# A change to a kernel

A Trainium2 kernel in raw Bass. Each change is traced through the code before it is run; then its result is given, and at the end why.

## The inputs

From the reference program:

~~~python
kernel_name = 'mk_rec_standalone_d1_rec_r8_23d28b'
_drawn_inputs = setup_inputs
def setup_inputs(seed: int=0):
    np.random.seed(seed)
    _w = jnp.asarray
    def _rec_inputs():
        import jax
        import jax.numpy as jnp
        _rk = jax.random.key(seed)
        r_inputs = -0.000611745 + 1.00059 * jax.random.normal(jax.random.fold_in(_rk, 1), (2048, 39, 16), jnp.float32)
        return r_inputs
    r_inputs = _rec_inputs()
    def _L0_rec_setup():
        import jax, jax.numpy as jnp
        import numpy as np
        B, M, K = (512, 39, 16)
        CIN_LAYERS = [128, 128, 128]
        key = jax.random.key(seed)
        ks = jax.random.split(key, 8)
        inputs = jax.random.normal(ks[0], (B, M, K), jnp.float32)
        params = {}
        h = M
        for i, f in enumerate(CIN_LAYERS):
            params[f'W{i}'] = jax.random.normal(ks[1 + 2 * i], (h * M, f), jnp.float32) * 0.05
            params[f'b{i}'] = jnp.zeros((f,), jnp.float32)
            h = f // 2
        out_size = sum((f // 2 for f in CIN_LAYERS))
        params['W_lin'] = jax.random.normal(ks[7], (out_size, 1), jnp.float32) * 0.05
        return {'inputs': inputs, **params}
    _L0_rec_all = _L0_rec_setup()
    _L0_rec_in = {k: v for k, v in _L0_rec_all.items() if k in ('W0', 'b0', 'W1', 'b1', 'W2', 'b2', 'W_lin')}
    del _L0_rec_all
    return {'r_inputs': r_inputs, 'L0_rec_W0': _L0_rec_in['W0'], 'L0_rec_b0': _L0_rec_in['b0'], 'L0_rec_W1': _L0_rec_in['W1'], 'L0_rec_b1': _L0_rec_in['b1'], 'L0_rec_W2': _L0_rec_in['W2'], 'L0_rec_b2': _L0_rec_in['b2'], 'L0_rec_W_lin': _L0_rec_in['W_lin']}
def setup_inputs(seed=0):
    import zlib
    import numpy as np
    out = dict(_drawn_inputs(seed))
    spreads = {'L0_rec_b0': (0.0, 0.1), 'L0_rec_b1': (0.0, 0.1), 'L0_rec_b2': (0.0, 0.458)}
    factors = {}
    for name, (base, spread) in spreads.items():
        noise = np.random.default_rng([zlib.crc32(name.encode()), seed]).standard_normal(out[name].shape)
        drawn = base * np.exp(spread * noise) if base else spread * noise
        out[name] = jnp.asarray(drawn.astype(out[name].dtype))
    for name, factor in factors.items():
        out[name] = (out[name] * factor).astype(out[name].dtype)
    return out
~~~

## The kernel

This version passes the check below.

~~~python
from contextlib import ExitStack
import concourse.bass as bass
from concourse import mybir
F32 = mybir.dt.float32
ALU = mybir.AluOpType
ACT = mybir.ActivationFunctionType
P = 128
QUAD = 32
BANK = 512
def cin_kernel(nc, x, w0, w0_mirror, w1, w2, b0, b1, b2, w_lin, out, dims):
    BATCH, M, K, F = dims
    HALF = F // 2
    NBLK = x.shape[0]
    NB = x.shape[2]
    BB = NB // K
    D = (M + 1) // 2
    DPC = P // M
    C0 = (D - 2) // DPC
    IC = M - QUAD
    ROWS0 = [DPC * M + (IC if c < 2 else 0) for c in range(C0)]
    QPT = P // QUAD
    T = M // QPT
    T2, T1 = T, T + 1
    CHUNKS = [(0, t) for t in range(T)] + [(0, T2)] + [(1, t) for t in range(T)] + [(0, T1)]
    CH = len(CHUNKS)
    ORDER = [CH - 1] + list(range(CH - 1))
    RUNS = [(0, 1), (1, 1), (2, 2), (4, 2), (6, 2), (8, 2), (10, 1), (11, 1), (12, 2), (14, 2), (16, 2), (18, 2)]
    RUN_OF = [n for n, (_, w) in enumerate(RUNS) for _ in range(w)]
    NR = len(RUNS)
    X0_GROUPS = [(0, 1), (1, 2), (2, 4), (4, C0)]
    XB_GROUPS = [(0, 1), (1, 3), (3, 5), (5, T)]
    NH = NB // BANK
    RING = 10
    U = 2
    assert NH == 2 and 2 * CH % RING == 0 and NBLK % U == 0 and HALF == 2 * QUAD and M == QPT * T + 3
    assert D == DPC * C0 + 2 and DPC * M + IC <= P
    STEPS = NBLK // U
    ROT_LOADS = [DPC + 1, DPC + 1, DPC, DPC]
    BC_T1, BC_T2 = len(XB_GROUPS), len(XB_GROUPS) + 1
    BC_LOADS = [QPT] * len(XB_GROUPS) + [1, 2]
    SMALL = 7
    TAIL_RUNS, TAIL = 8, 12
    LAST = NBLK - 1
    assert BATCH == P // QUAD * BANK
    with ExitStack() as ctx:
        def sb(name, shape):
            return ctx.enter_context(nc.sbuf_tensor(name, shape, F32))
        def ps(name, shape):
            return ctx.enter_context(nc.psum_tensor(name, shape, F32))
        def sem(name):
            return ctx.enter_context(nc.semaphore(name))
        w0_sb = sb("w0_sb", [P, C0 + 1, F])
        w1_sb = sb("w1_sb", [P, CH, F])
        w2_sb = sb("w2_sb", [P, CH, HALF])
        bias = sb("bias", [P, 3])
        wl_col = sb("wl_col", [P, 2])
        ones = sb("ones", [P, QUAD])
        x_rep = sb("x_rep", [P, NB])
        x_rot = sb("x_rot", [P, C0, NB])
        x_seed = sb("x_seed", [P, NB])
        x_rep_s = sb("x_rep_s", [P, BANK])
        x_rot_s = sb("x_rot_s", [P, BANK])
        x_bc = sb("x_bc", [P, U, T + 2, NB])
        prev = [[sb(f"prev{l}{a}", [P, NB]) for a in range(2)] for l in (1, 2)]
        prod = sb("prod", [P, RING, NB])
        w0m_sb = prod[:, RING - 1, 0:(C0 + 1) * F].rearrange("p (c f) -> p c f", f=F)
        res01 = [sb("res01", [P, NB]), x_seed]
        res2 = sb("res2", [P, BANK])
        sum01 = sb("sum01", [P, BB])
        sum2 = sb("sum2", [P, BB])
        pool = sb("pool", [P, BATCH])
        left2 = sb("left2", [P, NB])
        y_sb = x_seed[:, 0:BANK]
        acc0 = ps("acc0", [P, NH, BANK])
        acc1 = ps("acc1", [P, NH, BANK])
        acc2 = ps("acc2", [P, U, BANK])
        acc_y = ps("acc_y", [P, BANK])
        w0_loaded = sem("w0_loaded")
        w0_cleared = sem("w0_cleared")
        w0_ready = sem("w0_ready")
        w1_loaded = sem("w1_loaded")
        w2_loaded = sem("w2_loaded")
        small_loaded = sem("small_loaded")
        ones_ready = sem("ones_ready")
        split_loaded = sem("split_loaded")
        pairs_asked = sem("pairs_asked")
        rep_loaded = sem("rep_loaded")
        seed_cleared = sem("seed_cleared")
        seed_loaded = sem("seed_loaded")
        seed_spread = sem("seed_spread")
        rot_loaded = [sem(f"rot_loaded{g}") for g in range(len(X0_GROUPS))]
        bc_loaded = [[sem(f"bc_loaded{u}{g}") for g in range(len(XB_GROUPS) + 2)]
                     for u in range(U)]
        prod0_ready = sem("prod0_ready")
        prod_ready = sem("prod_ready")
        chunk_used = sem("chunk_used")
        split_used = sem("split_used")
        left_asked = sem("left_asked")
        acc0_full = sem("acc0_full")
        acc2_full = sem("acc2_full")
        prev_ready = [sem(f"prev{l}_ready") for l in (1, 2)]
        res01_ready = sem("res01_ready")
        res2_ready = sem("res2_ready")
        res2_cleared = sem("res2_cleared")
        sum01_ready = sem("sum01_ready")
        sum2_ready = sem("sum2_ready")
        pooled01 = sem("pooled01")
        pooled2 = sem("pooled2")
        y_ready = sem("y_ready")
        y_copied = sem("y_copied")
        y_stored = sem("y_stored")
        block = ctx.enter_context(nc.Block())
        @block.sync
        def _(sp):
            def rows_of(i, first, ap, col=0):
                base = x[i, first:first + 1, col:NB]
                return bass.AP(tensor=base.tensor, offset=base.offset, ap=ap)
            def load_split(i):
                for h in range(NH):
                    rows = slice(HALF * h, HALF * h + HALF)
                    src = rows_of(i, IC, [[NB, QUAD], [0, 2], [1, BANK]], BANK * h)
                    sp.dma_start(x_rep_s[rows, :], src).then_inc(split_loaded, 16)
                    src = rows_of(i, IC + D - 2, [[NB, QUAD], [NB, 2], [1, BANK]], BANK * h)
                    sp.dma_start(x_rot_s[rows, :], src).then_inc(split_loaded, 16)
            def load_pairs(i):
                for r, n in ((0, 48), (48, 48), (96, ROWS0[0] - 96)):
                    sp.dma_start(x_rep[r:r + n, :], x[i, r % M:r % M + n, :]).then_inc(rep_loaded, 16)
                for g, (c0, c1) in enumerate(X0_GROUPS):
                    for d in range(DPC):
                        src = rows_of(i, DPC * c0 + d, [[NB, M], [DPC * NB, c1 - c0], [1, NB]])
                        sp.dma_start(x_rot[M * d:M * d + M, c0:c1, :], src).then_inc(rot_loaded[g], 16)
                    if g < 2:
                        src = x[i, D - 2 + g:D - 2 + g + IC, :]
                        sp.dma_start(x_rot[DPC * M:DPC * M + IC, g, :], src).then_inc(rot_loaded[g], 16)
            def load_bc(i, u):
                for g, (t0, t1) in enumerate(XB_GROUPS):
                    for q in range(QPT):
                        src = rows_of(i, QPT * t0 + q, [[0, QUAD], [QPT * NB, t1 - t0], [1, NB]])
                        sp.dma_start(x_bc[QUAD * q:QUAD * q + QUAD, u, t0:t1, :], src).then_inc(bc_loaded[u][g], 16)
                for q in range(2):
                    src = rows_of(i, QPT * T + q, [[0, HALF], [1, NB]])
                    sp.dma_start(x_bc[HALF * q:HALF * q + HALF, u, T2, :], src).then_inc(bc_loaded[u][BC_T2], 16)
                src = rows_of(i, M - 1, [[0, P], [1, NB]])
                sp.dma_start(x_bc[:, u, T1, :], src).then_inc(bc_loaded[u][BC_T1], 16)
            load_split(0)
            load_pairs(0)
            sp.dma_start(w1_sb[:], w1).then_inc(w1_loaded, 16)
            sp.dma_start(w2_sb[:], w2).then_inc(w2_loaded, 16)
            sp.wait_ge(split_used, 1)
            sp.wait_ge(acc0_full, 1)
            load_split(1)
            load_pairs(1)
            load_bc(1, 1)
            sp.wait_ge(split_used, 2)
            load_split(2)
            sp.wait_ge(acc0_full, 2)
            load_pairs(2)
            sp.wait_ge(prod_ready, 2 * NR)
            load_bc(2, 0)
            sp.wait_ge(split_used, 3)
            load_split(3)
            sp.wait_ge(acc0_full, 3)
            load_pairs(3)
            sp.wait_ge(prod_ready, 4 * NR)
            load_bc(3, 1)
            with sp.Fori(1, STEPS - 1) as j:
                for u in range(U):
                    i = j * U + u
                    sp.wait_ge(split_used, i + 2)
                    load_split(i + 2)
                    sp.wait_ge(acc0_full, i + 2)
                    sp.sem_inc(pairs_asked, 1)
                    load_pairs(i + 2)
                    sp.wait_ge(prod_ready, i * (2 * NR) + 2 * NR)
                    load_bc(i + 2, u)
            sp.wait_ge(y_copied, 1)
            y_rows = x_seed[0:P - QUAD + 1:QUAD, 0:BANK]
            sp.dma_start(out, y_rows).then_inc(y_stored, 16)
            sp.wait_ge(y_stored, 16)
        @block.vector
        def _(dve):
            def seed(t):
                rows = ((0, HALF, T), (HALF, P, T + 1)) if t == T2 else ((0, P, T + 2 if t == T1 else t),)
                for r0, r1, row in rows:
                    nc.vector.stream_shuffle(x_bc[r0:r1, 0, t, :], x_seed[r0:r1, :],
                                             [row] * QUAD).then_inc(seed_spread, 1)
            def product_split(i):
                dve.wait_ge(split_loaded, i * (32 * NH) + 32 * NH)
                nc.vector.tensor_tensor(x_rot_s[:], x_rot_s[:], x_rep_s[:], ALU.mult).then_inc(prod0_ready, 1)
            def products0(i, seeds=()):
                dve.wait_ge(rep_loaded, i * (16 * 3) + 16 * 3)
                for g, (c0, c1) in enumerate(X0_GROUPS):
                    dve.wait_ge(rot_loaded[g], i * (16 * ROT_LOADS[g]) + 16 * ROT_LOADS[g])
                    for c in range(c0, c1):
                        r = x_rot[0:ROWS0[c], c, :]
                        nc.vector.tensor_tensor(r, r, x_rep[0:ROWS0[c], :], ALU.mult).then_inc(prod0_ready, 1)
                        if c < len(seeds):
                            seed(seeds[c])
            def product(layer, n, u, phase=0):
                pos, w = RUNS[n]
                a, t = CHUNKS[ORDER[pos]]
                s = (phase + pos) % RING
                old, new = prev[layer - 1][a], x_bc[:, u, t, :]
                if layer == 2 and t == T1:
                    k = slice(HALF * u, HALF * u + HALF)
                    mul = nc.vector.tensor_tensor(left2[k, :], old[k, :], new[k, :], ALU.mult)
                elif w == 2:
                    twice = old[:].rearrange("p (o n) -> p o n", o=1).to_broadcast([P, w, NB])
                    mul = nc.vector.tensor_tensor(prod[:, s:s + w, :], twice, x_bc[:, u, t:t + w, :], ALU.mult)
                elif t == T1:
                    for h in range(NH):
                        k, cols = slice(HALF * h, HALF * h + HALF), slice(BANK * h, BANK * h + BANK)
                        mul = nc.vector.tensor_tensor(prod[k, s, cols], old[k, cols], new[k, cols], ALU.mult)
                else:
                    mul = nc.vector.tensor_tensor(prod[:, s, :], old[:], new, ALU.mult)
                mul.then_inc(prod_ready, 1)
            def products1_seeded():
                spread = {0: 1, 1: 2, 2: 4, 3: 6, 4: 8, 5: 10, 6: 12}
                late = {2: (6,), 3: (7, 8), 4: (T2,)}
                for n, (pos, w) in enumerate(RUNS):
                    if n in spread:
                        dve.wait_ge(seed_spread, spread[n])
                    if pos in (0, 11):
                        dve.wait_ge(prev_ready[0], 1 if pos == 0 else 2)
                    dve.wait_ge(chunk_used, pos + w)
                    product(1, n, 0)
                    for t in late.get(n, ()):
                        seed(t)
            def products1(i, u, loads, first, phase=0):
                group = {t0: g for g, (t0, _) in enumerate(XB_GROUPS)}
                group[T1], group[T2] = BC_T1, BC_T2
                for n, (pos, w) in enumerate(RUNS):
                    a, t = CHUNKS[ORDER[pos]]
                    if a == 0 and t in group:
                        dve.wait_ge(bc_loaded[u][group[t]], loads * (16 * BC_LOADS[group[t]]))
                    if pos in (0, 11):
                        dve.wait_ge(prev_ready[0], i * 2 + (1 if pos == 0 else 2))
                    dve.wait_ge(chunk_used, first + pos + w)
                    product(1, n, u, phase)
            def products2(i, u, first, part=range(NR)):
                for n in part:
                    pos, w = RUNS[n]
                    if pos in (0, 11):
                        dve.wait_ge(prev_ready[1], i * 2 + (1 if pos == 0 else 2))
                    if pos > 0:
                        dve.wait_ge(chunk_used, first + pos + w)
                    product(2, n, u)
            def channel_sum(total, res):
                return nc.vector.tensor_reduce(total[:], res[:].rearrange("p (k b) -> p b k", b=BB),
                                               mybir.AxisListType.X, ALU.add)
            def channel_sum01(i, a):
                dve.wait_ge(res01_ready, i * 2 + 3)
                dve.wait_ge(pooled01, i + 1)
                channel_sum(sum01, res01[a]).then_inc(sum01_ready, 1)
                dve.wait_ge(sum01_ready, i + 3)
                nc.vector.tensor_scalar(pool[:, bass.ds(i * BB, BB)], sum01[:], wl_col[:, 0:1], None,
                                        ALU.mult).then_inc(pooled01, 1)
            def channel_sum2(i):
                dve.wait_ge(res2_ready, i + 3)
                dve.wait_ge(pooled2, i + 1)
                channel_sum(sum2, res2).then_inc(sum2_ready, 1)
                dve.wait_ge(sum2_ready, i + 2)
                dve.wait_ge(pooled01, i + 2)
                column = pool[:, bass.ds(i * BB, BB)]
                nc.vector.scalar_tensor_tensor(column, sum2[:], wl_col[:, 1:2], column, ALU.mult,
                                               ALU.add).then_inc(pooled2, 1)
            nc.vector.memset(ones[:], 1.0).then_inc(ones_ready, 1)
            nc.vector.memset(res2[:], 0.0).then_inc(res2_cleared, 1)
            dve.sem_inc(sum01_ready, 2)
            dve.sem_inc(sum2_ready, 1)
            dve.sem_inc(pooled01, 1)
            dve.sem_inc(pooled2, 1)
            dve.wait_ge(w0_loaded, 32)
            nc.vector.memset(w0m_sb[0:M, 0, :], 0.0).then_inc(w0_cleared, 1)
            dve.wait_ge(w0_cleared, 1)
            nc.vector.tensor_tensor(w0_sb[:], w0_sb[:], w0m_sb, ALU.add).then_inc(w0_ready, 1)
            product_split(0)
            dve.wait_ge(seed_loaded, 16 * 2 * QPT)
            products0(0, [T1, 0, 1, 2, 3])
            seed(4)
            seed(5)
            products1_seeded()
            product_split(1)
            products0(1)
            products2(0, 0, CH)
            product_split(2)
            products1(1, 1, 1, 2 * CH)
            products0(2)
            dve.wait_ge(small_loaded, 16 * SMALL)
            channel_sum01(0, 0)
            products2(1, 1, 3 * CH)
            with dve.Fori(1, STEPS - 1) as j:
                for u in range(U):
                    i = j * U + u
                    product_split(i + 1)
                    products1(i, u, j + u, i * (2 * CH))
                    channel_sum2(i - 2)
                    products0(i + 1)
                    channel_sum01(i - 1, 1 - u)
                    products2(i, u, i * (2 * CH) + CH)
            n = (LAST - 1) * (2 * CH)
            product_split(LAST)
            products1(LAST - 1, 0, STEPS - 1, n)
            channel_sum2(LAST - 3)
            products0(LAST)
            channel_sum01(LAST - 2, 1)
            products2(LAST - 1, 0, n + CH, range(TAIL_RUNS))
            products1(LAST, 1, STEPS, n + CH + TAIL, TAIL)
            channel_sum2(LAST - 2)
            products2(LAST - 1, 0, n + 2 * CH, range(TAIL_RUNS, NR))
            channel_sum01(LAST - 1, 0)
            products2(LAST, 1, n + 3 * CH)
            channel_sum2(LAST - 1)
            channel_sum01(LAST, 1)
            channel_sum2(LAST)
            dve.wait_ge(y_ready, 1)
            nc.vector.tensor_copy(y_sb, acc_y[:]).then_inc(y_copied, 1)
        @block.gpsimd
        def _(pool):
            nc.gpsimd.memset(x_seed[:], 0.0).then_inc(seed_cleared, 1)
        @block.tensor
        def _(pe):
            def split(acc, w, rhs, start, stop):
                for h in range(NH):
                    k = slice(HALF * h, HALF * h + HALF)
                    for o in range(2):
                        f = slice(HALF * o, HALF * o + HALF)
                        mm = nc.tensor.matmul(acc[f, h, :], w[k, f], rhs[h], start=start, stop=stop)
                return mm
            def full(acc, w, rhs, start, stop):
                for h in range(NH):
                    mm = nc.tensor.matmul(acc[:, h, :], w, rhs[:, BANK * h:BANK * h + BANK], start=start, stop=stop)
                return mm
            def keep_warm(n):
                for _ in range(n):
                    nc.tensor.matmul(acc_y[:], res2[:, 0:P], res2[:], start=True, stop=True)
            def layer0_split(i):
                pe.wait_ge(prod0_ready, i * (C0 + 1) + 1)
                pe.sem_inc(left_asked, 1)
                split(acc0, w0_sb[:, C0, :], [x_rot_s[0:HALF, :], x_rot_s[HALF:P, :]],
                      True, False).then_inc(split_used, 1)
            def layer0(i):
                for c in range(C0):
                    pe.wait_ge(prod0_ready, i * (C0 + 1) + c + 2)
                    k = ROWS0[c]
                    mm = full(acc0, w0_sb[0:k, c, :], x_rot[0:k, c, :], False, c == C0 - 1)
                mm.then_inc(acc0_full, 1)
            def layer1(i, runs, phase=0, ahead=True):
                pe.wait_ge(res01_ready, i * 2 + 1)
                for pos, c in enumerate(ORDER):
                    pe.wait_ge(prod_ready, runs + RUN_OF[pos] + 1)
                    s = (phase + pos) % RING
                    if pos == 0:
                        pe.sem_inc(left_asked, 1)
                        split(acc1, w1_sb[:, c, :], [prod[0:HALF, s, 0:BANK], prod[HALF:P, s, BANK:NB]],
                              True, False).then_inc(chunk_used, 1)
                        if ahead:
                            pe.wait_ge(res01_ready, i * 2 + 2)
                            layer0_split(i + 1)
                    else:
                        full(acc1, w1_sb[:, c, :], prod[:, s, :], False, pos == CH - 1).then_inc(chunk_used, 1)
            def layer2(i, u, runs, part=range(1, CH)):
                if part[0] == 1:
                    pe.wait_ge(res2_ready, i + 1)
                for pos in part:
                    pe.wait_ge(prod_ready, runs + RUN_OF[pos] + 1)
                    for h in range(NH):
                        mm = nc.tensor.matmul(acc2[HALF * h:HALF * h + HALF, u, :], w2_sb[:, ORDER[pos], :],
                                              prod[:, pos % RING, BANK * h:BANK * h + BANK],
                                              start=(pos == 1), stop=False)
                    mm.then_inc(chunk_used, 2 if pos == 1 else 1)
            def layer2_left(blocks=range(U)):
                for u in blocks:
                    k = slice(HALF * u, HALF * u + HALF)
                    for h in range(NH):
                        mm = nc.tensor.matmul(acc2[HALF * h:HALF * h + HALF, u, :], w2_sb[k, CH - 1, :],
                                              left2[k, BANK * h:BANK * h + BANK], start=False, stop=True)
                mm.then_inc(acc2_full, 1)
            pe.sem_inc(chunk_used, RING)
            pe.wait_ge(res2_cleared, 1)
            keep_warm(5)
            pe.wait_ge(w0_ready, 1)
            layer0_split(0)
            layer0(0)
            keep_warm(4)
            pe.wait_ge(w1_loaded, 16)
            layer1(0, 0, ahead=False)
            pe.wait_ge(res01_ready, 2)
            layer0_split(1)
            layer0(1)
            pe.wait_ge(w2_loaded, 16)
            layer2(0, 0, NR)
            layer1(1, 2 * NR)
            layer0(2)
            layer2(1, 1, 3 * NR)
            layer2_left()
            with pe.Fori(1, STEPS - 1) as j:
                for u in range(U):
                    i = j * U + u
                    layer1(i, i * (2 * NR))
                    layer0(i + 1)
                    layer2(i, u, i * (2 * NR) + NR)
                layer2_left()
            n = (LAST - 1) * (2 * NR)
            layer1(LAST - 1, n)
            layer0(LAST)
            layer2(LAST - 1, 0, n + NR, range(1, TAIL))
            layer1(LAST, n + NR + TAIL_RUNS, TAIL, ahead=False)
            layer2(LAST - 1, 0, n + 2 * NR, range(TAIL, CH))
            layer2_left([0])
            layer2(LAST, 1, n + 3 * NR)
            layer2_left([1])
            pe.wait_ge(ones_ready, 1)
            pe.wait_ge(pooled2, 1 + NBLK)
            for q in range(P // QUAD):
                mm = nc.tensor.matmul(acc_y[QUAD * q:QUAD * q + QUAD, :], ones[:],
                                      pool[:, BANK * q:BANK * q + BANK], start=True, stop=True)
            mm.then_inc(y_ready, 1)
        @block.scalar
        def _(act):
            def spread(dst, acc, layer):
                src = acc[HALF:P, :, :].rearrange("p h n -> p (h n)")
                for g in range(2):
                    op = nc.scalar.activation(dst[0][HALF * g:HALF * g + HALF, :], src, ACT.Relu,
                                              bias=bias[HALF:P, layer:layer + 1])
                op.then_inc(prev_ready[layer], 1)
                for q in range(QPT):
                    h = HALF + QUAD * ((q + 1) % 2)
                    op = nc.scalar.activation(dst[1][QUAD * q:QUAD * q + QUAD, :],
                                              acc[h:h + QUAD, :, :].rearrange("p h n -> p (h n)"), ACT.Relu,
                                              bias=bias[h:h + QUAD, layer:layer + 1])
                op.then_inc(prev_ready[layer], 1)
            def keep01(acc, layer, a):
                nc.scalar.activation(res01[a][HALF * layer:HALF * layer + HALF, :],
                                     acc[0:HALF, :, :].rearrange("p h n -> p (h n)"), ACT.Relu,
                                     bias=bias[0:HALF, layer:layer + 1]).then_inc(res01_ready, 1)
            def evacuate0(i, a):
                act.wait_ge(acc0_full, i + 1)
                spread(prev[0], acc0, 0)
                act.wait_ge(sum01_ready, i + 1)
                keep01(acc0, 0, a)
            def evacuate1(i, a, used):
                act.wait_ge(chunk_used, used + RING)
                spread(prev[1], acc1, 1)
                keep01(acc1, 1, a)
            def evacuate2(i, u, full):
                act.wait_ge(acc2_full, full)
                act.wait_ge(sum2_ready, i + 1)
                nc.scalar.activation(res2[:], acc2[:, u, :], ACT.Relu, bias=bias[:, 2:3]).then_inc(res2_ready, 1)
            act.dma_start(w0_sb[:], w0).then_inc(w0_loaded, 16)
            act.dma_start(w0m_sb, w0_mirror).then_inc(w0_loaded, 16)
            act.wait_ge(seed_cleared, 1)
            for q in range(QPT):
                base = x[0, q:q + 1, :]
                rows = bass.AP(tensor=base.tensor, offset=base.offset, ap=[[QPT * NB, T], [1, NB]])
                act.dma_start(x_seed[QUAD * q:QUAD * q + T, :], rows).then_inc(seed_loaded, 16)
                act.dma_start(x_seed[QUAD * q + T:QUAD * q + T + 3, :], x[0, QPT * T:M, :]).then_inc(seed_loaded, 16)
            act.dma_start(bias[:, 0:1], b0).then_inc(small_loaded, 16)
            act.dma_start(bias[:, 1:2], b1).then_inc(small_loaded, 16)
            for g in range(2):
                act.dma_start(bias[HALF * g:HALF * g + HALF, 2:3], b2[0:HALF, :]).then_inc(small_loaded, 16)
                act.dma_start(wl_col[HALF * g:HALF * g + HALF, 1:2],
                              w_lin[2 * HALF:3 * HALF, :]).then_inc(small_loaded, 16)
            act.dma_start(wl_col[:, 0:1], w_lin[0:2 * HALF, :]).then_inc(small_loaded, 16)
            act.sem_inc(res01_ready, 1)
            act.wait_ge(res2_cleared, 1)
            nc.scalar.activation(sum2[0:1, 0:1], res2[0:1, 0:1], ACT.Relu)
            act.sem_inc(res2_ready, 2)
            act.wait_ge(small_loaded, 16 * SMALL)
            evacuate0(0, 0)
            for i in range(U):
                evacuate1(i, i, i * (2 * CH) + CH)
                evacuate0(i + 1, 1 - i)
            with act.Fori(1, STEPS - 1) as j:
                for u in range(U):
                    i = j * U + u
                    evacuate2(i - 2, u, j)
                    evacuate1(i, u, i * (2 * CH) + CH)
                    evacuate0(i + 1, 1 - u)
            n = (LAST - 1) * (2 * CH)
            evacuate2(LAST - 3, 0, STEPS - 1)
            evacuate1(LAST - 1, 0, n + CH)
            evacuate0(LAST, 1)
            evacuate2(LAST - 2, 1, STEPS - 1)
            act.wait_ge(prod_ready, (LAST - 1) * (2 * NR) + 3 * NR)
            evacuate1(LAST, 1, n + 2 * CH + TAIL)
            evacuate2(LAST - 1, 0, STEPS)
            evacuate2(LAST, 1, STEPS + 1)
def kernel(r_inputs, L0_rec_W0, L0_rec_b0, L0_rec_W1, L0_rec_b1, L0_rec_W2, L0_rec_b2, L0_rec_W_lin):
    import numpy as np
    import concourse.bacc as bacc
    from concourse.bass_utils import run_bass_kernel_spmd
    x, W0, W1, W2 = (np.asarray(a) for a in (r_inputs, L0_rec_W0, L0_rec_W1, L0_rec_W2))
    BATCH, M, K = x.shape
    F = W0.shape[1]
    H = F // 2
    BB = 1024 // K
    D = (M + 1) // 2
    xb = x.reshape(BATCH // BB, BB, M, K).transpose(0, 2, 3, 1).reshape(BATCH // BB, M, K * BB)
    xb = np.concatenate([xb, xb[:, 0:D - 1]], axis=1)
    C0, IC = 6, M - 32
    c, p = np.meshgrid(np.arange(C0), np.arange(128), indexing="ij")
    extra = (p >= 3 * M) & (c < 2) & (p < 3 * M + IC)
    d, i = np.where(extra, D - 2 + c, 3 * c + np.minimum(p // M, 2)), p % M
    split = np.arange(128) % 64
    d = np.concatenate([d, D - 2 + split[None] % 2]).T
    i = np.concatenate([i, IC + split[None] // 2]).T
    W0 = W0.reshape(M, M, F)
    w0, w0_mirror = W0[i, (i + d) % M], W0[(i + d) % M, i]
    T = M // 4
    chunks = [(0, t) for t in range(T + 1)] + [(1, t) for t in range(T)] + [(0, T + 1)]
    q, r = np.divmod(np.arange(128), 32)
    h = np.stack([32 * ((q + a) % 2) + r for a, _ in chunks], axis=1)
    m = np.stack([4 * t + q if t < T else 4 * T + q // 2 if t == T else 0 * q + M - 1 for _, t in chunks], axis=1)
    w1, w2 = W1[h * M + m], W2[h * M + m][:, :, 0:H]
    ins = {"x": xb, "w0": w0, "w0_mirror": w0_mirror, "w1": w1, "w2": w2,
           "b0": np.asarray(L0_rec_b0).reshape(F, 1), "b1": np.asarray(L0_rec_b1).reshape(F, 1),
           "b2": np.asarray(L0_rec_b2).reshape(F, 1), "w_lin": np.asarray(L0_rec_W_lin)}
    nc = bacc.Bacc("TRN2", target_bir_lowering=False, num_devices=1, dynamic_dma_scratch_size=1024)
    arrays, args = {}, []
    for name, v in ins.items():
        arrays[name] = np.ascontiguousarray(v)
        args.append(nc.dram_tensor(name, v.shape, mybir.dt.from_np(v.dtype), kind="ExternalInput").ap())
    args.append(nc.dram_tensor("out", (4, BATCH // 4), F32, kind="ExternalOutput").ap())
    cin_kernel(nc, *args, (BATCH, M, K, F))
    r = run_bass_kernel_spmd(nc, [arrays], core_ids=[0])
    return r.results[0]["out"].reshape(BATCH, 1)
~~~

## The check

Each version is built for the chip and then run in the instruction-level simulator with its race detector on. The run must end, and the outputs must be finite and agree with the reference within bounds. A version can fail by a data race, a semaphore race, a deadlock, NaN or inf, wrong values, a read of memory that it has not written, or a refusal by the build. The simulator fills memory that was never written with NaN and refuses most reads of bytes that still belong to an earlier tile.

## Change 1, to the kernel above

~~~diff
--- before.py
+++ after.py
@@ -70,11 +70,14 @@
         sum2 = sb("sum2", [P, BB])
         pool = sb("pool", [P, BATCH])
         left2 = sb("left2", [P, NB])
+        wl2_all = sb("wl2_all", [P, QUAD])
         y_sb = x_seed[:, 0:BANK]
+        y_last = x_seed[0:QUAD, BANK:BANK + BB]
         acc0 = ps("acc0", [P, NH, BANK])
         acc1 = ps("acc1", [P, NH, BANK])
         acc2 = ps("acc2", [P, U, BANK])
         acc_y = ps("acc_y", [P, BANK])
+        acc_last = acc0[0:QUAD, 0, 0:BB]
         w0_loaded = sem("w0_loaded")
         w0_cleared = sem("w0_cleared")
         w0_ready = sem("w0_ready")
@@ -106,6 +109,9 @@
         sum2_ready = sem("sum2_ready")
         pooled01 = sem("pooled01")
         pooled2 = sem("pooled2")
+        wl2_ready = sem("wl2_ready")
+        last_ready = sem("last_ready")
+        last_copied = sem("last_copied")
         y_ready = sem("y_ready")
         y_copied = sem("y_copied")
         y_stored = sem("y_stored")
@@ -173,10 +179,13 @@
                     load_pairs(i + 2)
                     sp.wait_ge(prod_ready, i * (2 * NR) + 2 * NR)
                     load_bc(i + 2, u)
-            sp.wait_ge(y_copied, 1)
-            y_rows = x_seed[0:P - QUAD + 1:QUAD, 0:BANK]
-            sp.dma_start(out, y_rows).then_inc(y_stored, 16)
-            sp.wait_ge(y_stored, 16)
+            sp.wait_ge(y_copied, 2)
+            rows = P // QUAD
+            sp.dma_start(out[0:rows - 1, :], y_sb[0:P - 2 * QUAD + 1:QUAD, :]).then_inc(y_stored, 16)
+            sp.dma_start(out[rows - 1:rows, 0:BANK - BB], y_sb[P - QUAD:P - QUAD + 1, 0:BANK - BB]).then_inc(y_stored, 16)
+            sp.wait_ge(last_copied, 1)
+            sp.dma_start(out[rows - 1:rows, BANK - BB:BANK], y_last[0:1, :]).then_inc(y_stored, 16)
+            sp.wait_ge(y_stored, 48)
         @block.vector
         def _(dve):
             def seed(t):
@@ -287,6 +296,7 @@
             products1(1, 1, 1, 2 * CH)
             products0(2)
             dve.wait_ge(small_loaded, 16 * SMALL)
+            nc.vector.tensor_scalar(wl2_all[:], ones[:], wl_col[:, 1:2], None, ALU.mult).then_inc(wl2_ready, 1)
             channel_sum01(0, 0)
             products2(1, 1, 3 * CH)
             with dve.Fori(1, STEPS - 1) as j:
@@ -312,9 +322,8 @@
             products2(LAST, 1, n + 3 * CH)
             channel_sum2(LAST - 1)
             channel_sum01(LAST, 1)
-            channel_sum2(LAST)
-            dve.wait_ge(y_ready, 1)
-            nc.vector.tensor_copy(y_sb, acc_y[:]).then_inc(y_copied, 1)
+            dve.wait_ge(last_ready, 1)
+            nc.vector.tensor_copy(y_last, acc_last).then_inc(last_copied, 1)
         @block.gpsimd
         def _(pool):
             nc.gpsimd.memset(x_seed[:], 0.0).then_inc(seed_cleared, 1)
@@ -359,22 +368,23 @@
                             layer0_split(i + 1)
                     else:
                         full(acc1, w1_sb[:, c, :], prod[:, s, :], False, pos == CH - 1).then_inc(chunk_used, 1)
-            def layer2(i, u, runs, part=range(1, CH)):
-                if part[0] == 1:
+            def layer2(i, u, runs, part=range(1, CH), opened=False):
+                if part[0] == 1 and not opened:
                     pe.wait_ge(res2_ready, i + 1)
                 for pos in part:
                     pe.wait_ge(prod_ready, runs + RUN_OF[pos] + 1)
                     for h in range(NH):
                         mm = nc.tensor.matmul(acc2[HALF * h:HALF * h + HALF, u, :], w2_sb[:, ORDER[pos], :],
                                               prod[:, pos % RING, BANK * h:BANK * h + BANK],
-                                              start=(pos == 1), stop=False)
+                                              start=(pos == 1 and not opened), stop=(pos == CH - 1 and opened))
                     mm.then_inc(chunk_used, 2 if pos == 1 else 1)
-            def layer2_left(blocks=range(U)):
-                for u in blocks:
+            def layer2_left(first=None):
+                for u in range(U):
                     k = slice(HALF * u, HALF * u + HALF)
                     for h in range(NH):
                         mm = nc.tensor.matmul(acc2[HALF * h:HALF * h + HALF, u, :], w2_sb[k, CH - 1, :],
-                                              left2[k, BANK * h:BANK * h + BANK], start=False, stop=True)
+                                              left2[k, BANK * h:BANK * h + BANK],
+                                              start=(u == first), stop=(u != first))
                 mm.then_inc(acc2_full, 1)
             pe.sem_inc(chunk_used, RING)
             pe.wait_ge(res2_cleared, 1)
@@ -407,15 +417,24 @@
             layer2(LAST - 1, 0, n + NR, range(1, TAIL))
             layer1(LAST, n + NR + TAIL_RUNS, TAIL, ahead=False)
             layer2(LAST - 1, 0, n + 2 * NR, range(TAIL, CH))
-            layer2_left([0])
-            layer2(LAST, 1, n + 3 * NR)
-            layer2_left([1])
+            pe.wait_ge(res2_ready, LAST + 1)
+            pe.wait_ge(prod_ready, n + 3 * NR + 1)
+            pe.sem_inc(left_asked, 1)
+            layer2_left(first=1)
+            layer2(LAST, 1, n + 3 * NR, opened=True)
             pe.wait_ge(ones_ready, 1)
-            pe.wait_ge(pooled2, 1 + NBLK)
+            pe.wait_ge(pooled2, 1 + LAST)
             for q in range(P // QUAD):
-                mm = nc.tensor.matmul(acc_y[QUAD * q:QUAD * q + QUAD, :], ones[:],
-                                      pool[:, BANK * q:BANK * q + BANK], start=True, stop=True)
+                n = BANK - BB if q == P // QUAD - 1 else BANK
+                mm = nc.tensor.matmul(acc_y[QUAD * q:QUAD * q + QUAD, 0:n], ones[:],
+                                      pool[:, BANK * q:BANK * q + n], start=True, stop=True)
             mm.then_inc(y_ready, 1)
+            pe.wait_ge(wl2_ready, 1)
+            pe.wait_ge(res2_ready, LAST + 3)
+            for k in range(BANK // BB):
+                nc.tensor.matmul(acc_last, wl2_all[:], res2[:, BB * k:BB * k + BB], start=(k == 0), stop=False)
+            pe.wait_ge(pooled01, 1 + NBLK)
+            nc.tensor.matmul(acc_last, ones[:], pool[:, BATCH - BB:BATCH], start=False, stop=True).then_inc(last_ready, 1)
         @block.scalar
         def _(act):
             def spread(dst, acc, layer):
@@ -485,7 +504,13 @@
             act.wait_ge(prod_ready, (LAST - 1) * (2 * NR) + 3 * NR)
             evacuate1(LAST, 1, n + 2 * CH + TAIL)
             evacuate2(LAST - 1, 0, STEPS)
-            evacuate2(LAST, 1, STEPS + 1)
+            act.wait_ge(chunk_used, n + 4 * CH + RING)
+            act.wait_ge(sum2_ready, LAST + 1)
+            nc.scalar.activation(res2[:], acc2[:, 1, :], ACT.Relu, bias=bias[:, 2:3]).then_inc(res2_ready, 1)
+            act.wait_ge(y_ready, 1)
+            top = P - QUAD
+            nc.scalar.activation(y_sb[0:top, :], acc_y[0:top, :], ACT.Copy).then_inc(y_copied, 1)
+            nc.scalar.activation(y_sb[top:P, 0:BANK - BB], acc_y[top:P, 0:BANK - BB], ACT.Copy).then_inc(y_copied, 1)
 def kernel(r_inputs, L0_rec_W0, L0_rec_b0, L0_rec_W1, L0_rec_b1, L0_rec_W2, L0_rec_b2, L0_rec_W_lin):
     import numpy as np
     import concourse.bacc as bacc
~~~

### Trace

1. Hunks in order.
 - Allocation: adds `wl2_all` [128,32]; `y_last` = `x_seed[0:32, 512:576]`; `acc_last` = `acc0[0:32, 0, 0:64]`. Semaphores `wl2_ready`, `last_ready`, `last_copied` are new.
 - SP tail: the store becomes three DMAs, waiting `y_copied` 2, `last_copied` 1 and `y_stored` 48.
 - DVE: `wl2_all` is built before the loop. In the tail, `channel_sum2(LAST)` and the `y_ready` wait with its copy are removed, and a copy of `acc_last` is added.
 - PE: `layer2(opened)` and `layer2_left(first)` change. The tail runs the left parts first, shortens the last `acc_y` matmul to 448 columns, and sums block 31 in `acc_last`.
 - ACT: the last evacuation waits on `chunk_used`, then two Copy activations write `y_sb`.

2. Constants: NBLK 32, LAST 31, STEPS 16, CH 20, NR 12, RING 10, BB 64, NB 1024. The new SBUF buffer costs 128 bytes per partition, and no PSUM bank is added.

3. `wl2_all`: does the DVE read `ones` and `wl_col` after they are written? `dve.wait_ge(small_loaded, 16 * SMALL)` covers `wl_col`. The `ones` memset precedes the `w0m_sb` memset, whose `w0_cleared` the DVE waits for, and VectorE is strict FIFO by the Trainium skill's PSUM page. PE waits `wl2_ready` 1. Ordered.

4. Tail `prod_ready`: 720 at entry; `products1(30)` gives 732, eight runs give 740, `products1(31)` 752, four runs 756, and run 0 of `products2(31)` 757. PE waits `n + 3 * NR + 1` = 757, so both halves of `left2` are written. Can this stall? That run needs `prev_ready[1]` 63, from `evacuate1(31)`, which waits `chunk_used` 1200+40+12+10 = 1262. PE has issued 10+1200+20+12+20 = 1262 by the end of `layer1(31)`. No cycle arises there.

5. The `res2_ready` wait of 32 is met by `evacuate2(29)` (2 at the start, then i+3 after block i). ACT issues it before `evacuate1(31)`, so acc2 bank u=1 is free. `layer2_left(first=1)` leaves u=0 with start False and stop True, and opens u=1 with start True for each 64-partition half. The two h halves lie in different quadrants, so neither clears the other. `layer2(opened=True)` then accumulates with start False, closing at pos 19.

6. `acc2_full` reaches 15 after the loop (1 + 14) and 16 after the single tail increment; `evacuate2(30, 0, 16)` is met. `chunk_used` after `layer2(30)` is 1270, and after `layer2(31)` (2 + 18) it is 1290. ACT waits `n + 4 * CH + RING` = 1200+80+10 = 1290, exactly the final matmul. DVE's largest wait is 1280, reachable.

7. Rewriting `res2`: ACT waits `sum2_ready` 32, which `channel_sum2(30)` produces (i+2), so the earlier reduce has finished. The activation brings `res2_ready` to 34, matching PE's `LAST + 3`.

8. Arithmetic of `acc_last`: the eight slices of `res2` times `wl2_all` sum channels and partitions, as `channel_sum2` followed by the ones matmul did. The last matmul adds `pool[:, 1984:2048]`, holding block 31's 01 part once `pooled01` is 33 = `1 + NBLK`. Only k=0 has start True. Values agree.

9. Are acc0's earlier readers done before `acc_last` is written? `evacuate0(31)` precedes the activation that brings `res2_ready` to 34 on ACT's FIFO, and PE waits 34. DVE reads `acc_last` only after `last_ready`. Closed.

10. `acc_y`: PE waits `pooled2` 32, i.e. blocks 0 to 30 are complete. The last matmul reads columns 1536 to 1983, so the DVE write of 1984 to 2047 for block 31 does not overlap. ACT reads `acc_y[0:96, :]` and `acc_y[96:128, 0:448]`, while PE works in acc0's bank: no bank conflict.

11. Who else uses the bytes of `y_sb`? `res01 = [sb("res01", [P, NB]), x_seed]` makes `x_seed` the second res01 buffer, and `y_sb = x_seed[:, 0:BANK]`. Block 31 uses that buffer: `evacuate0(LAST, 1)` and `evacuate1(LAST, 1)` write it, and `channel_sum01(LAST, 1)` reads all 1024 columns with `tensor_reduce`. Previously the DVE wrote `y_sb` after `y_ready`, which needed `pooled2` 33, a value produced only after that reduce.

12. Is ACT's new write ordered after that reduce? DVE order is `channel_sum2(LAST - 1)`, which takes `pooled2` to 32, then `channel_sum01(LAST, 1)`. PE is released for the `acc_y` matmuls by `pe.wait_ge(pooled2, 1 + LAST)` = 32, before the reduce need start. `mm.then_inc(y_ready, 1)` follows those four matmuls. PE's `pe.wait_ge(pooled01, 1 + NBLK)` stands after the `y_ready` increment.

13. ACT's own waits near the tail are `chunk_used` 1290, `sum2_ready` 32 and `y_ready` 1. `sum2_ready` 32 comes from the reduce in `channel_sum2(30)`, also before the reduce of block 31. ACT's last `sum01_ready` wait is in `evacuate0(31, 1)`, value 32, while the block 31 reduce raises it to 34. So no wait path joins the DVE read of `x_seed[:, 0:512]` to the ACT writes `nc.scalar.activation(y_sb[0:top, :], ...)` and the second Copy. The removed final `channel_sum2(LAST)` had supplied this order. The four matmuls may take longer than the reduce, but that is timing and not an order.

14. Remaining: `y_last` is written by DVE after `last_ready`, which follows `pooled01` 33 and so the reduce; its columns 512 to 575 are disjoint from `y_sb`. SP waits both Copies and then `last_copied`, and 48 equals three stores. Output slices cover rows 0 to 2 and the two parts of row 3.

15. Weighing: counts, flags and sums hold, and no deadlock was found. The one fault is the unordered pair on `x_seed[:, 0:512]`: DVE's block 31 channel reduce reading against ACT's Copy writing. It is missing on every schedule as an ordering, even where timing would leave the values right. The forecast is a data race reported by the detector.

Verdict before the run: it fails with a data race (chance of passing: 6 in 100).

### Result

The version failed with a data race.

~~~text
RaceCondition: Single-core race (core 0)
WRITE(x_seed) without proper synchronization with prior op READ(x_seed) which is DVE instruction #1166, but this WRITE is only synchronized with DVE instructions through #1165.
Prior Instruction I-1220 : DVE TensorReduce wait:S[pooled01]>=32 out=[dt.float32@sum01_set:[[64, 128], [1, 64]]] in=[dt.float32@x_seed_set:[[1024, 128], [1, 64], [64, 16]]] op=AluOpType.add axis=AxisListType.X  update:S[sum01_ready]++1
Current Instruction I-2482 : ACT Activation wait:S[y_ready]>=1 out=[dt.float32@x_seed_set:[[1024, 96], [1, 512]]] in=[dt.float32@acc_y_set:[[512, 96], [1, 512]], 0, 1, 0] func=ActivationFunctionType.Copy  update:S[y_copied]++1
~~~

## Trying a fix

Steps 11 to 13 found it: the READ is the TensorReduce of `channel_sum01(LAST, 1)`, waiting `pooled01` 32, and the WRITE is ACT's 96-partition Copy, waiting only `y_ready` 1. ACT must wait for that reduce's own increment, which takes `sum01_ready` to 34, before both Copies.

~~~diff
--- before.py
+++ after.py
@@ -508,4 +508,5 @@
             act.wait_ge(sum2_ready, LAST + 1)
             nc.scalar.activation(res2[:], acc2[:, 1, :], ACT.Relu, bias=bias[:, 2:3]).then_inc(res2_ready, 1)
+            act.wait_ge(sum01_ready, LAST + 3)
             act.wait_ge(y_ready, 1)
             top = P - QUAD
~~~

`sum01_ready` starts at 2 and gains one per block, so 34 is reached only when the block 31 reduce completes; both Copies then follow it. That reduce needs `res01_ready` 65 and `pooled01` 32, neither of which depends on anything behind the new wait, so no cycle arises. `y_last` and `y_sb` use disjoint columns, and the acc0, acc2 and store counts hold on a recount. A second race hidden by the first is the small remaining risk. Chance of passing: 93 in 100.

The patched version passed the check.

The run confirms that no race or deadlock is left in the simulator; the patched version was not run on a chip. The wait cures the fault. It gives up the overlap of the two Copies with block 31's reduce. `res01[0]` could hold the result instead: its last reader, `channel_sum01(30, 0)`, is already covered through `pooled2` 32. The pass does not show separately that the second Copy needed the wait.

## Why change 1 failed

The deciding rule is that two engines' accesses to the same bytes, at least one of them a write, need a chain of waits between them; here the code and the message show none. The old tail's copy stood behind that reduce in DVE's own queue and behind `pooled2` 33. The Trainium skill's architecture page calls unsynchronized access by independent engines a real hazard, so a chip could sum overwritten data; whether timing lets it happen was not run.

The trace in hindsight. The forecast was right, by the real cause, and steps 11 to 13 decided it. Recounted: `prod_ready` 757, `chunk_used` 1262, 1270 and 1290, `acc2_full` 16, `res2_ready` 34, `pooled01` 33, `sum01_ready` 34. The message names the first Copy; the second, on rows 96 to 127, lacked the same order, though no message names it. The patched version leaves the PE tail, `acc_last` and the semaphore increments unchanged, so its pass supports steps 3 to 10 in the simulator. It also leaves `y_last` in `x_seed`, so the pass supports step 14's order there and its stores.

To carry over. When a write moves to another engine, or a wait that held it back is lowered or removed, list every alias of the destination and check that every earlier read and write of those bytes is still ordered before it.
